# A change to a kernel

A Trainium2 kernel in Tile. Each change is traced through the code before it is run; then its result is given, and at the end why.

## The inputs

From the reference program:

~~~python
kernel_name = 'mk_adaln_d2_jaxref_r8_4d150e'
~~~

The reference program's inputs, by name, type and shape:

~~~text
L0_attn_x: float32 [4, 1024, 128]
L0_attn_qkv_w: float32 [384, 128]
L0_attn_out_w: float32 [128, 128]
L0_attn_out_b: float32 [128]
L0_ffn_router_w: float32 [8, 128]
L0_ffn_expert_w1: float32 [8, 512, 128]
L0_ffn_expert_b1: float32 [8, 512]
L0_ffn_expert_w2: float32 [8, 128, 512]
L0_ffn_expert_b2: float32 [8, 128]
L0_c: float32 [4, 128]
L0_wmod: float32 [128, 768]
L1_attn_in_proj_w: float32 [384, 128]
L1_attn_in_proj_b: float32 [384]
L1_attn_out_proj_w: float32 [128, 128]
L1_attn_out_proj_b: float32 [128]
L1_attn_Qp_w: float32 [64, 128]
L1_attn_Qp_b: float32 [64]
L1_attn_Kp_w: float32 [64, 128]
L1_attn_Kp_b: float32 [64]
L1_attn_Vp_w: float32 [128, 128]
L1_attn_Vp_b: float32 [128]
L1_attn_lam: float32 []
L1_attn_ff1_w: float32 [512, 128]
L1_attn_ff1_b: float32 [512]
L1_attn_ff2_w: float32 [128, 512]
L1_attn_ff2_b: float32 [128]
L1_attn_ln1_g: float32 [128]
L1_attn_ln1_b: float32 [128]
L1_attn_ln2_g: float32 [128]
L1_attn_ln2_b: float32 [128]
L1_ffn_Wr: float32 [128, 8]
L1_ffn_W1: float32 [8, 128, 512]
L1_ffn_b1: float32 [8, 512]
L1_ffn_W2: float32 [8, 512, 128]
L1_ffn_b2: float32 [8, 128]
L1_c: float32 [4, 128]
L1_wmod: float32 [128, 768]
~~~

## The kernel

This version passes the check below. Parts that the changes do not touch are left out, as marked.

~~~python
import math
from contextlib import ExitStack, nullcontext
import concourse.bass as bass
import concourse.tile as tile
from concourse import mybir
from concourse.masks import make_causal_mask, make_identity, make_upper_triangular
from concourse._compat import with_exitstack
F32 = mybir.dt.float32
AF = mybir.ActivationFunctionType
ALU = mybir.AluOpType
AX = mybir.AxisListType
PSUM = bass.MemoryType.PSUM
P = 128
B, T, C = 4, 1024, 128
NT = T // P
NH = T // 512
E, FF, NK = 8, 512, 4
H, DH, R = 16, 8, 64
G = 4
KK = int(T * 0.2)
CAP = int(T / E * 1.25)
PLACES = (640, CAP)
RUNS = (((0, 3), (3, 2)), ((0, 2),))
DEEP = (P, CAP // 2)
FAR = 65536.0
EPS = 1e-5
MASKED = -3.0e38
KEY_MIN, KEY_PAD, KEY_CHOSEN = -88.0, -1000.0, -2000.0
SEEK, AIM, DEV = 5, KK - 8, 0.8532
MID = float(T - (AIM + KK))
WIDE, STAY = 0.5, 0.85
# ... lines 32 to 37 stand in the diff
    nc = tc.nc
    order = ExitStack()
    order.enter_context(tc.manual_schedule())
    const = ctx.enter_context(tc.tile_pool(name="const", bufs=1))
    small = ctx.enter_context(tc.tile_pool(name="small", bufs=2))
    fs_ctx, a0_ctx, f0_ctx = ExitStack(), ExitStack(), ExitStack()
    fs = fs_ctx.enter_context(tc.tile_pool(name="fs", bufs=1))
    a0 = a0_ctx.enter_context(tc.tile_pool(name="a0", bufs=2))
    psb = order.enter_context(tc.tile_pool(name="big", bufs=2, space=PSUM))
    ps = order.enter_context(tc.tile_pool(name="ps", bufs=3, space=PSUM))
    psa = order.enter_context(tc.tile_pool(name="av", bufs=1, space=PSUM))
    def load(name, shape, src, eng=nc.sync, pool=const, **kw):
        t = pool.tile(shape, F32, name=name, **kw)
        eng.dma_start(out=t, in_=src)
        return t
    def rows_from(src, n):
        return src.rearrange("(o r) c -> o r c", o=1).to_broadcast([P, n, C])
    x = const.tile([P, B, NT, C], F32, name="x")
    def load_x(b):
        for h in range(2):
            t0 = b * T + h * 512
# ... lines 59 to 71 left out
    rows = load("rows", [P, len(ROWS), C], rows_from(a["rows"], len(ROWS)))
    row = {n: rows[:, k, :] for k, n in enumerate(ROWS)}
# ... lines 74 to 76 left out
    wm.append(load("wm1", [P, 6 * C], a["wmod1"], nc.sync, a0, bufs=1))
    ident = const.tile([P, P], F32, name="ident")
    make_identity(nc, ident)
    mhalf = const.tile([P, NT], F32, name="mhalf")
    nc.gpsimd.memset(mhalf, -0.5)
    causal = a0.tile([P, P], F32, name="causal", bufs=1)
    make_causal_mask(nc, causal, mask_val=MASKED)
    zero = a0.tile([P, 256], F32, name="zero", bufs=1)
    nc.gpsimd.memset(zero, 0.0)
    earlier = const.tile([P, P], F32, name="earlier")
    make_upper_triangular(nc, earlier, diag=False)
    ones = const.tile([P, P], F32, name="ones")
    nc.gpsimd.memset(ones, 1.0)
    halves = const.tile([P, NT], F32, name="halves")
    nc.gpsimd.memset(halves, 0.5)
# ... lines 92 to 105 stand in the diff
        w2 = wpool.tile([P, E, NK, C], F32, tag="w2", name=f"w2_{l}")
        for e in range(E):
            if l == 0:
                nc.sync.dma_start(out=w1[:, e], in_=a["w1_0"][:, e])
# ... lines 110 to 118 left out
    in_w = const.tile([P, 3, H, DH], F32, name="in_w")
    in_b = const.tile([P, 2], F32, name="in_b")
    o_w = const.tile([P, C], F32, name="o_w")
# ... lines 122 to 125 left out
    for g in range(G):
        for j in range(4):
            to, at = slice((4 * g + j) * DH, (4 * g + j + 1) * DH), slice(32 * j, 32 * j + DH)
            nc.sync.dma_start(out=o_w[to, :], in_=a["o_w"][at, g, :])
            nc.sync.dma_start(out=in_b[to, :], in_=a["in_b"][at, :, g])
    b1 = [load(f"b1_{l}", [P, E * NK], a[f"b1_{l}"]) for l in range(2)]
    v_b = load(
        "v_b", [P, H, DH],
        a["v_b"].rearrange("o (n d) -> o n d", d=32)[:, :, :DH].to_broadcast([P, H, DH]),
    )
    o_b = load("o_b", [P, C], a["o_w"][DH : DH + 1, 0, :].to_broadcast([P, C]))
    two_w = const.tile([P, 2, 2, R], F32, name="two_w")
    two_b = const.tile([P, 2], F32, name="two_b")
# ... lines 139 to 143 left out
    vp_w = load("vp_w", [P, C], a["vp_w"])
    ff1_w = load("ff1_w", [P, FF], a["ff1_w"])
    ff1_b = load("ff1_b", [P, NK], a["ff1_b"])
    ff2_w = load("ff2_w", [P, NK, C], a["ff2_w"])
# ... lines 148 to 153 stand in the diff
    ninth = const.tile([P, 1], F32, name="ninth")
    sig = const.tile([P, 1], F32, name="sig")
    osig = const.tile([P, 1], F32, name="osig")
    hscale = 1.0 / math.sqrt(DH)
    plus = const.tile([P, 1], F32, name="plus")
    gram2 = const.tile([R, 2, R], F32, name="gram2")
    weigh = const.tile([P, 3], F32, name="weigh")
    def constants():
        for e in range(E):
            nc.gpsimd.memset(base[0][:, e : e + 1], float(e * PLACES[0] + 1))
        nc.gpsimd.memset(flags, 0.0)
        yield "G", ("G", 1.0)
        for e in range(E):
# ... lines 167 to 173 stand in the diff
        )
        nc.vector.tensor_scalar_mul(in_b[:, 0:1], in_b[:, 0:1], hscale)
        nc.vector.tensor_scalar(osig, sig, -1.0, 1.0, ALU.mult, ALU.add)
        nc.vector.tensor_scalar_mul(o_b, o_b, sig)
        yield "G!", ("D", 0.8)
        nc.gpsimd.memset(plus[:R], 1.0)
        nc.gpsimd.memset(plus[R:], 0.0)
        nc.gpsimd.memset(gram2, 0.0)
        nc.gpsimd.memset(weigh, 0.0)
        nc.gpsimd.memset(weigh[R:, 0:1], 1.0)
        yield "G", ("G", 0.8)
        nc.gpsimd.tensor_copy(
            in_w.rearrange("p s n d -> p (s n) d"),
            spread.rearrange("p s g (j d) -> p (s g j) d", d=32)[:, :, :DH],
        )
        yield "", ("G", 1.0)
    cols = [const.tile([P, 6, B], F32, name=f"cols{l}") for l in range(2)]
    ga0 = a0.tile([P, B, C], F32, name="ga0", bufs=1)
# ... lines 192 to 194 left out
    gate_b = [gb0, brow1[:, :, 1, :]]
    sc = const.tile([P, 2, B], F32, name="sc")
    def columns(l):
        pc = ps.tile([P, 6, B], F32, tag="ms", name=f"pc{l}")
# ... lines 199 to 212 left out
    def modulated(l):
        columns(l)
        yield "D", ("P", 1.9), ("D", 1.0)
        cl = cols[l]
        if l == 0:
            todo = [
                ([cl[:, k, b : b + 1] for b in range(B)], t)
                for k, t in ((2, ga0), (4, ffn0[:, :, 0]), (3, ffn0[:, :, 1]), (5, gb0))
            ]
        else:
            todo = [([cl[:, k, b : b + 1] for k in (2, 5, 0, 1)], brow1[:, b]) for b in range(B)]
        for k, (src, to) in enumerate(todo):
            wide_ = a0.tile([P, 4, P], F32, tag="wide_", name=f"wide{l}{k}", bufs=1)
            for i, c in enumerate(src):
                nc.vector.tensor_copy(wide_[:, i, :], c.to_broadcast([P, P]))
            yield "", ("D", 0.7)
            pr = ps.tile([P, 4, C], F32, tag="ms", name=f"prm{l}{k}")
            for i in range(4):
                nc.tensor.matmul(pr[:, i, :], lhsT=wide_[:, i, :], rhs=ident, start=True, stop=True)
            nc.scalar.copy(to, pr)
            yield "D", ("P", 1.1), ("A", 0.6)
            if l == 0 and k == 0:
                for b in range(B):
                    nc.vector.tensor_mul(vo_g[:, b, :], vo_w, ga0[:, b, :])
                    nc.vector.tensor_mul(gob[:, b, :], row["out_b"], ga0[:, b, :])
                yield "D", ("D", 2.8)
# ... lines 239 to 242 left out
    def normalized(dst, src, name):
        n = src.shape[1]
        st = small.tile([P, n, 6], F32, tag="ln_st", name=f"st_{name}", bufs=1)
# ... lines 246 to 263 left out
    def spend(*ops, after=None, shared=False, free=free, banks=banks):
        t = free["P"] if after is None else after
        last = ""
        for e, us in ops:
# ... lines 268 to 276 left out
            last = e
# ... lines 278 to 296 left out
    class Part:
# ... lines 298 to 312 left out
        def may(self, n):
# ... lines 314 to 365 left out
        while any(not p.over for p in parts):
# ... lines 367 to 374 left out
    def fours(h):
        return slice(4 * h, 4 * h + 4)
    def normal(dst, src, name, hs=(0, 1)):
        kind = name[:2].replace("0", "1")
        its = [4 * h + k for h in hs for k in range(4)]
        at = slice(its[0], its[-1] + 1)
# ... lines 381 to 401 left out
    def by_gpsimd(op, t, r, hs=(0, 1)):
        for h in hs:
            op(t[:, fours(h), :], t[:, fours(h), :], r(h))
    def rows_of(r, n=NT):
        return r.unsqueeze(1).to_broadcast([P, n, C])
    def transposed(dst, src, ps, name, scale=None, shift=None):
        for h in range(NH):
            pt = ps.tile([P, 4, P], F32, tag="ms", name=f"pt_{name}{h}")
# ... lines 410 to 418 left out
    def routed(l, b, hT, wgt, wgtT, pool, ps, places=None, hs=(0, 1)):
        n = 4 * len(hs)
        behind = l == 0 and b % 2 or hs == (1,)
        before_more = l == 0 and b % 2 == 0 or hs == (0,)
        pl = ps.tile([P, NT, E], F32, tag="ms", name=f"pl{l}{b}")
        pl = pl[:, :n]
        for i in range(n):
            t0 = (4 * hs[0] + i) * P
# ... lines 427 to 483 left out
            pp = ps.tile([P, NT, E], F32, tag="ms", name=f"pp{b}")[:, :n]
# ... lines 485 to 492 left out
        if places is not None:
            into, outof, both = places
            full = new("r_full", [P, NT, E])
            nc.vector.tensor_scalar(full, pp, PLACES[l] - 0.5, FAR, ALU.is_ge, ALU.mult)
            nc.vector.tensor_tensor(full, full, chosen, ALU.mult)
            nc.vector.tensor_tensor(
                lg, pp, base[l].unsqueeze(1).to_broadcast([P, n, E]), ALU.add
            )
            nc.vector.tensor_tensor(lg, lg, full, ALU.add)
            nc.vector.tensor_tensor(lg, lg, chosen, ALU.mult)
            yield "D", ("D", 1.5)
            at = new("r_at", [P, NT, 2])
            nc.vector.tensor_reduce(at[:, :, 0], lg, AX.X, ALU.max)
            nc.vector.tensor_reduce(at[:, :, 1], lg, AX.X, ALU.add)
            nc.vector.tensor_tensor(at[:, :, 1], at[:, :, 1], at[:, :, 0], ALU.subtract)
            nc.vector.tensor_tensor(lg, lg, wide(at[:, :, 0]), ALU.is_equal)
            nc.vector.tensor_tensor(lg, lg, wgt, ALU.mult)
            yield "D", ("D", 1.0)
            nc.vector.tensor_reduce(both[:, :, 0], lg, AX.X, ALU.add)
# ... lines 512 to 521 stand in the diff
        for h in range(NH):
            pw = ps.tile([P, 4, P], F32, tag="ms", name=f"pw{l}{b}{h}")
            for k in range(4):
                nc.tensor.transpose(pw[:E, k, :], wgt[:, 4 * h + k, :], ident)
# ... lines 526 to 529 left out
    def experts(l, w1, w2, act, run=""):
        with tc.tile_pool(name=f"ffn{l}{run}", bufs=2) as fp, tc.tile_pool(
            name=f"ffn_ps{l}{run}", bufs=2, space=PSUM
        ) as ps, tc.tile_pool(name=f"ffn_ps1{l}{run}", bufs=1, space=PSUM) as ps1:
            b2 = load(f"b2_{l}{run}", [E, C], a[f"b2_{l}"], nc.sync, fp, bufs=1)
            hTs, wgts, wgtTs = [], [], []
            for b in range(B):
                xn = fp.tile([P, NT, C], F32, tag="xn", name=f"xn{l}{b}")
                normalized(xn, x[:, b], f"f{l}{b}")
                hT = fp.tile([P, T], F32, tag="hT", bufs=B, name=f"hT{l}{b}")
# ... lines 540 to 563 left out
                py = ps.tile([P, 4, C], F32, tag="py", name=f"py{l}{b}{h}{e}")
# ... lines 565 to 575 left out
            def begin(b, h):
                acc = fp.tile([P, 4, C], F32, tag="acc", name=f"acc{l}{b}{h}")
                pb = ps1.tile([P, 4, C], F32, tag="pb", name=f"pb{l}{b}{h}")
                for i in range(4):
                    t0 = (4 * h + i) * P
# ... lines 581 to 586 left out
            def end(b, h, acc):
                xs = x[:, b, 4 * h : 4 * h + 4, :]
                nc.gpsimd.tensor_mul(acc, acc, rows_of(gate_b[l][:, b, :], 4))
                nc.gpsimd.tensor_add(xs, xs, acc)
                if l == 1:
                    t0 = b * T + h * 512
                    nc.sync.dma_start(
                        out=out[t0 : t0 + 512].rearrange("(i p) c -> p i c", p=P), in_=xs
                    )
            pending = None
            for b in range(B):
                for h in range(NH):
                    acc = begin(b, h)
                    for e in range(E):
                        hid = up(b, h, e)
                        if pending is not None:
                            down(*pending[:5])
                            if pending[2] == E - 1:
                                end(pending[0], pending[1], pending[4])
                        pending = (b, h, e, hid, acc)
# ... lines 607 to 617 stand in the diff
                xh = xn[:, fours(h), :]
                nc.vector.tensor_tensor(xh, xh, rows_of(ffn0[:, b, 0, :], 4), ALU.mult)
                nc.vector.tensor_tensor(xh, xh, rows_of(ffn0[:, b, 1, :], 4), ALU.add)
                yield "D" if h == 0 else "", ("D", 1.4)
            if b:
                yield (lambda: b - 1 in queued), sends0[b - 1].finish
        hT = turn()
        for h in hs:
            pt = ps.tile([P, 4, P], F32, tag="ms", name=f"ptf{l}{b}{h}")
            for k in range(4):
                nc.tensor.transpose(pt[:, k, :], xn[:, 4 * h + k, :], ident)
            pt = pt.rearrange("p k t -> p (k t)")
            if l == 0:
                nc.scalar.copy(hT[:, half(h)], pt)
            else:
                nc.scalar.activation(
                    hT[:, half(h)], pt, AF.Identity,
                    bias=cols[l][:, 3, b : b + 1], scale=cols[l][:, 4, b : b + 1],
                )
            yield "!" if h != hs[-1] else "", ("P", 1.1), ("A", 0.7)
# ... lines 638 to 657 stand in the diff
                )
                tc.declare_no_dep(to.ins, group=f"sent{l}{q}", reason="places differ")
# ... lines 660 to 690 stand in the diff
            e, _, m = u
            if k0 == 0:
                hids[u] = fp.tile([P, NK, most * p], F32, tag="hid", name=f"hid{l}{q}")
            ph = psb.tile([P, 2, 512], F32, tag="big", name=f"ph{l}{q}")
            for k in range(k0, k0 + 2):
                nc.tensor.matmul(
                    ph[:, k - k0, : m * p], lhsT=w1[:, e, k * P : (k + 1) * P],
                    rhs=hss[u][:, : m * p], start=True, stop=True,
                )
            for k in range(k0, k0 + 2):
                nc.scalar.activation(
                    hids[u][:, k, : m * p], ph[:, k - k0, : m * p], act,
                    bias=b1[l][:, e * NK + k : e * NK + k + 1],
                )
        def down(u):
            e, _, m = u
            py = ps.tile([P, m, C], F32, tag="ms", name=f"py{l}{q}")
            for i in range(m):
                for k in range(NK):
                    nc.tensor.matmul(
                        py[:p, i, :], lhsT=hids[u][:, k, i * p : (i + 1) * p],
                        rhs=w2[:, e, k, :], start=(k == 0), stop=(k == NK - 1),
# ... lines 713 to 719 stand in the diff
        for i in range(len(units) + 2):
            if i < len(units):
                u = units[i]
                if i + 2 < len(units):
                    load(units[i + 2])
                pt, hs = shift(u)
                if l:
                    nc.vector.tensor_scalar(
# ... lines 728 to 733 stand in the diff
            if 1 <= i <= len(units):
                u = units[i - 1]
                for k0 in range(0, NK, 2):
                    up(u, k0)
                    us = u[2] * p / 512.0
                    yield "A!" if k0 == 0 else "!", ("P", 2.1 * us), ("A", 0.45 + 0.75 * us)
# ... lines 740 to 749 stand in the diff
                y_of[i] = ys(i)
                for k, y in enumerate(y_of[i]):
# ... lines 752 to 760 stand in the diff
            if i >= 2:
                j = i - 2
# ... lines 763 to 787 stand in the diff
    sg = small.tile([P, 2, B], F32, name="sg")
    nc.scalar.activation(sg, cT, AF.Sigmoid)
    nc.scalar.activation(sig, lam, AF.Sigmoid)
    nc.vector.tensor_mul(sc, sg, cT)
    fold = []
    for k in range(3):
        pt = ps.tile([P, P], F32, tag="ms", name=f"ptw{k}")
        nc.tensor.transpose(pt, qkv[:, k * C : (k + 1) * C], ident)
        fold.append(a0.tile([P, C], F32, name=f"fold{k}", bufs=1))
        nc.vector.tensor_copy(fold[k], pt)
    qk_w = a0.tile([P, C], F32, name="qk_w", bufs=1)
    vo_w = a0.tile([P, C], F32, name="vo_w", bufs=1)
    for lhs, rhs, dst, scale in (
        (fold[0], fold[1], qk_w, 1.0 / math.sqrt(C)), (fold[2], out_w, vo_w, 1.0)
    ):
        pq = ps.tile([P, C], F32, tag="ms", name="pfold")
# ... lines 804 to 808 left out
    def begin0(b):
        xn = a0.tile([P, NT, C], F32, name="xn", bufs=1)
        yield from normal(xn, x[:, b], "a0")
        hT = a0.tile([P, T], F32, name="hT")
        for h in range(NH):
            pt = ps.tile([P, 4, P], F32, tag="ms", name="pta0")
# ... lines 815 to 823 left out
            pq = ps.tile([P, 512], F32, tag="ms", name="pqa0")
# ... lines 825 to 828 left out
        for h in range(NH):
            pv = ps.tile([P, 4, C], F32, tag="ms", name="pva0")
            for k in range(4):
                t0 = (4 * h + k) * P
# ... lines 833 to 856 left out
    def turned0(b, qt, pr):
        prT = a0.tile([P, NT, P], F32, name="prT")
        for k0 in range(0, qt + 1, 4):
            k1 = min(qt + 1, k0 + 4)
            pt = ps.tile([P, 4, P], F32, tag="ms", name="pt0")
# ... lines 862 to 870 left out
    def attended0(b, qt, prT, z):
# ... lines 872 to 879 left out
        nc.vector.scalar_tensor_tensor(xt, pa, rz, xt, ALU.mult, ALU.add)
        spend(("P", (qt + 1) * 0.27), ("D", 0.6))
    before = tc.dram_tile([B, P, NT * C], F32, name="before")
    def sent0(b):
        nc.sync.dma_start(out=before[b], in_=x[:, b].rearrange("p i c -> p (i c)"))
        xn = fs.tile([P, NT, C], F32, tag="xns", name=f"xns{b}", bufs=2)
        def turn():
            return fs.tile([P, T], F32, tag="hTs", name=f"hTs{b}")
        yield from sent_out(0, b, xn, turn, fs)
    tiles = [(b, qt) for b in range(B) for qt in (0, 7, 1, 6, 2, 5, 3, 4)]
    first = Part(modulated(0))
    begins0 = [Part(begin0(b), 18.8, 8 * b - 6.0, 8 * b - 1.0) for b in range(B)]
    sends0 = [Part(sent0(b), 47.5, 8 * b + 9.1, 8 * b + 12.0) for b in range(B)]
# ... lines 893 to 899 stand in the diff
    for _ in range(2):
        begins0[0].go()
    first.finish()
    begins0[0].finish()
    scored, turns = {}, {}
    def slot(n):
        for _ in range(6):
            may = [p for p in beside if p.first <= n and p.fits(0.3 if p in begins0 else 1.0, 1.5)]
            most = max(may, key=lambda p: p.lag(n), default=None)
            if most is None or most.lag(n) <= 0.0:
                return
            most.go()
# ... lines 912 to 923 left out
    drain(beside[len(begins0) + len(sends0) :] + sends0[:2])
    works0 = [
        Part(worked_on(0, q, w1_0, w2_0, b2r0, AF.Gelu, f0), after=[sends0[2 * q + 1]])
# ... lines 927 to 931 left out
    def attention(general):
        with tc.tile_pool(name=f"a1{general}", bufs=1) as ap, ExitStack() as wp_ctx:
# ... lines 934 to 944 left out
            st = {}
            def turned(dst, src, hs=(0, 1)):
                for h in hs:
                    pt = ps.tile([P, 4, P], F32, tag="ms", name="pt1")
# ... lines 949 to 952 left out
            last = None if general else B - 1
# ... lines 954 to 962 left out
                    pq = ps.tile([P, 512], F32, tag="ms", name="pqg")
# ... lines 964 to 980 left out
            def project(b, u):
                yield until(begins[b], "near", b)
                if u >= 2:
                    assert ("qk", u - 1) in st[b]
                g = u % 4
                if b == last:
                    qg, kg, cs = qgs[u % 2], kgs[(0, 2, 1)[u % 3]], half(u // 4)
                else:
                    qg, kg, cs = qgs[u % 2], kgs[u % 2], slice(0, T)
                for s, to, cs in ((1, kg, slice(0, T)), (0, qg, cs)):
                    for j in range(4):
                        n = (4 * g + j) * DH
                        nc.sync.dma_start(
                            out=to[32 * j : 32 * j + DH, cs], in_=qk[b][s, n : n + DH, cs]
                        )
                st[b]["qk", u] = qg, kg
                yield "", ("-", 4.0)
            def begin(b):
# ... lines 999 to 1005 stand in the diff
                    yield "", ("G", 2.5)
                hT = o["hT"] = ap.tile([P, T], F32, tag="hT1", name="hT1")
                yield from turned(hT, h_)
                for h in range(NH):
                    pv = ps.tile([P, 4, C], F32, tag="ms", name="pvh")
                    for k in range(4):
                        t0 = (4 * h + k) * P
                        nc.tensor.matmul(
                            pv[:, k, :], lhsT=hT[:, t0 : t0 + P], rhs=in_w[:, 2].rearrange("p n d -> p (n d)"), start=True, stop=True
                        )
                    pv = pv.rearrange("p k (n d) -> p k n d", d=DH)
                    vb = v_b.unsqueeze(1)
                    if h == 0:
                        nc.vector.tensor_tensor(
                            v_first[b % 2][:, :, :DH], pv[:, 0], v_b, ALU.add
# ... lines 1021 to 1038 left out
                        pq = ps.tile([P, 512], F32, tag="ms", name="pq1")
# ... lines 1040 to 1047 left out
                for h in range(NH):
                    pv = ps.tile([P, 4, C], F32, tag="ms", name="pv1")
                    for k in range(4):
                        t0 = (4 * h + k) * P
# ... lines 1052 to 1067 left out
                pn = ps.tile([P, NT, R], F32, tag="ms", name="pkn")
# ... lines 1069 to 1079 left out
                pg = ps.tile([R, R + 1], F32, tag="ms", name="pg")
# ... lines 1081 to 1091 left out
                    pu = ps.tile([P, 512], F32, tag="ms", name="pu")
# ... lines 1093 to 1100 left out
                pe = ps.tile([P, NT, 3], F32, tag="ms", name="pe")
# ... lines 1102 to 1142 left out
            def ended(b, qt, ex, z):
                if "sp" not in st[b] and (b or not general):
                    yield over(ends[b - 1] if b else gets0[-1])
                if "sp" not in st[b]:
                    st[b]["sp"] = ap.tile([P, NT, C], F32, tag="sp", name="sp")
                exT = wp.tile([P, NT, P], F32, name="exT", bufs=1)
                for h in range(NH):
                    pt = ps.tile([P, 4, P], F32, tag="ms", name="ptk")
# ... lines 1151 to 1155 left out
                po = ps.tile([P, C + 1], F32, tag="ms", name="po1")
# ... lines 1157 to 1313 left out
                pt = ps.tile([P, 4, P], F32, tag="ms", name="ptm")
# ... lines 1315 to 1324 left out
            def maxima(b, g, h):
# ... lines 1326 to 1329 left out
                for q in range(4):
                    t0 = (4 * h + q) * P
# ... lines 1332 to 1349 left out
                pw = ps.tile([P, 512], F32, tag="ms", name="pw")
# ... lines 1351 to 1355 left out
            def values(b, g, h, k, part):
# ... lines 1357 to 1363 left out
                for j in range(4):
                    if k:
                        v = v_more[b % 2][:, k - 1, 4 * g + j, :]
                        to = pav[32 * j : 32 * j + DH + 1, cs]
                    else:
                        v = v_first[b % 2][:, 4 * g + j, :]
                        to = pav[32 * j : 32 * j + 32, cs]
                    nc.tensor.matmul(
                        to, lhsT=v, rhs=pr[:, j, cs], start=(k == 0),
# ... lines 1373 to 1380 left out
            def divided(b, g, h, raw):
                if (g, h) == (0, 0):
                    st[b]["cn"] = ap.tile([P, NT, G, 4, DH], F32, tag="cn", name="cn")
                pr = ps.tile([P, 4, P], F32, tag="ms", name="pr")
# ... lines 1385 to 1394 left out
            def end(b, hs=(0, 1)):
                o = st[b]
                h_, sp = o["h_"], o["sp"]
# ... lines 1398 to 1405 left out
                for h in hs:
                    pdn = ps.tile([P, 4, C], F32, tag="ms", name="pdn")
                    for k in range(4):
                        t0 = (4 * h + k) * P
# ... lines 1410 to 1425 left out
                for q in range(2 * hs[0], 2 * hs[-1] + 2):
                    hid = ap.tile([P, NK, 256], F32, name="hid1")
                    for k0 in range(0, NK, 2):
                        ph = ps.tile([P, 2, 256], F32, tag="ms", name="ph1")
# ... lines 1430 to 1440 left out
                    pf = ps.tile([P, 2, C], F32, tag="ms", name="pf")
# ... lines 1442 to 1448 left out
                    nc.vector.tensor_tensor(xs, pf, xs, ALU.add)
                    yield "!" if q < 2 * hs[-1] + 1 else "D", ("P", 1.8), ("D", 0.45)
                yield from normal(sp, x1, f"l2{b}", hs)
                for t in (row["ln2_g"], row["ln2_b"], brow1[:, b, 0, :]):
                    op = nc.gpsimd.tensor_add if t is row["ln2_b"] else nc.gpsimd.tensor_mul
                    by_gpsimd(op, sp, lambda _: rows_of(t, 4), hs)
                    yield "", ("G", 1.25 * len(hs))
                by_gpsimd(nc.gpsimd.tensor_add, x[:, b], lambda h: sp[:, fours(h), :], hs)
                yield "", ("G", 1.25 * len(hs))
            units = [(b, g, h) for b in range(B) for g in range(G) for h in range(NH)]
            if last:
                units[8 * last :] = [(last, g, h) for h in range(NH) for g in range(G)]
            steps = [(*u, k) for u in units for k in range(NT)]
            per = len(steps) // B
            begins, ends, projects, tops, sends = {}, {}, {}, {}, {}
# ... lines 1464 to 1470 stand in the diff
                yield from sends_of(b, (h,))
            for b in range(B):
                n = b * per
                begins[b] = Part(begin(b), 49.0, n - 45, n - 18)
                for g in range(G):
# ... lines 1476 to 1493 stand in the diff
                elif b < B -  1:
                    parts = [
                        Part(looked(b, 0), 106.0, n - 2, n + 51),
                        Part(looked(b, 1), 106.0, n + 20, n + 62),
# ... lines 1498 to 1505 stand in the diff
                    if b == last:
                        ends[b, f].after = [part]
            sides = [*begins.values(), *projects.values(), *tops.values(), *ends.values()]
# ... lines 1509 to 1512 left out
            def between(n):
                for _ in range(10):
                    may = [p for p in urgent + sides if p.may(n)]
                    now = outlook()
                    worth, best = max(((p.worth(n, now), -i) for i, p in enumerate(may)), default=(0, 0))
                    if worth <= 0.0:
                        return
                    best = may[-best]
                    best.go()
# ... lines 1522 to 1533 left out
            with tc.manual_schedule() if general else nullcontext():
                if general:
                    begins[0].finish()
                else:
                    ys = ap.tile([P, NT, C], F32, tag="sp", name="ys0")
# ... lines 1539 to 1545 stand in the diff
                        begins[b].after = [gets0[b]]
                    sides += gets0[2:]
                    early = Part(prologue(), after=[begins[0], projects[0, 0]])
                    projects[0, 0].after = [begins[0]]
# ... lines 1550 to 1558 left out
                for n, (b, g, h, k) in enumerate(steps):
# ... lines 1560 to 1562 left out
                    for j0 in (0, 2):
# ... lines 1564 to 1569 left out
                        if n % per == 0 and n and j0:
# ... lines 1571 to 1573 left out
                        if b == last and n % per == per // 2 and j0:
# ... lines 1575 to 1578 left out
                for f in range(len(parts)):
                    tops[B - 1, f].finish()
                finish(urgent)
                wp_ctx.close()
# ... lines 1583 to 1597 stand in the diff
            nc.sync.dma_start(out=x[:, b].rearrange("p i c -> p (i c)"), in_=before[b])
        with tc.tile_pool(name="w0g", bufs=1) as wpool:
            w1, w2 = expert_weights(0, wpool)
            experts(0, w1, w2, AF.Gelu, "g")
        with tc.tile_pool(name="bigg", bufs=2, space=PSUM) as psb, tc.tile_pool(
            name="psg", bufs=3, space=PSUM
        ) as ps, tc.tile_pool(name="avg", bufs=1, space=PSUM) as psa:
            attention(1)
        with tc.tile_pool(name="w1g", bufs=1) as wpool:
            w1, w2 = expert_weights(1, wpool)
            experts(1, w1, w2, AF.Relu, "g")
def _laid_out(i):
    import numpy as np
    f = {k: np.asarray(v) for k, v in i.items()}
    def heads(w):
        w = w.reshape(G, 4, DH, *w.shape[1:])
        p = np.zeros((G, 4, 32, *w.shape[3:]), w.dtype)
# ... lines 1615 to 1675 left out
~~~

## The check

Each version is built for the chip and then run in the instruction-level simulator with its race detector on. The run must end, and the outputs must be finite and agree with the reference within bounds. A version can fail by a data race, a semaphore race, a deadlock, NaN or inf, wrong values, a read of memory that it has not written, or a refusal by the build. The simulator fills memory that was never written with NaN and refuses most reads of bytes that still belong to an earlier tile. Tile gives a tile its slot at its first write; tiles of one tag take their slots in the order in which the code first writes them, while other ready work may be reordered; a deadlock over slots is found when the kernel is built. The race detector takes semaphore waits and drains, with what follows from them, as order. Queue order serves between TensorE's matmuls and transposes, except in the row-tile case below; on another engine it does not order a compute instruction's write after an earlier compute instruction's read, whatever the distance. It also counts as data races, when nothing orders them, two engines on one PSUM bank and 32-partition quadrant, reads included; two matmuls from different row tiles of one tiling mode into one bank and quadrant; and two Pool instructions in which different Q7 cores both read or both write the same 16 partitions, the cores being counted from each operand's start partition. A wait on an engine's compute instruction covers its earlier compute instructions. Most reads of SBUF or PSUM bytes last written under another tensor's name are refused, padding included.

## Change 1, to the kernel above

~~~diff
--- before.py
+++ after.py
@@ -32,6 +32,7 @@
 GROUPS, SOON, EARLY_P, EARLY, AHEAD = 3, 0.5, -0.3, -0.1, 0.03
 LOST, LATE = 0.2, 0.5
 TAX_A, TAX_D = (0.4, 3), (1.5, 2)
+LAST = (16, 16, 32, 1, 33, 14, 60, 34, 47, 60)
 ROWS = ["out_b", "vp_b", "ff2_b", "ln1_g", "ln1_b", "ln2_g", "ln2_b"]
 @with_exitstack
 def kernel_body(ctx: ExitStack, tc: tile.TileContext, a: dict, out: bass.AP):
@@ -92,14 +93,21 @@
     sent, done = [], []
     for l, n in enumerate(PLACES):
         of = range(B if l else B // 2)
-        sent.append([tc.dram_tile([E * n, C], F32, name=f"sent{l}{b}") for b in of])
-        done.append([tc.dram_tile([E * n, C], F32, name=f"done{l}{b}") for b in of])
+        sent.append([tc.dram_tile([E * n, C + l], F32, name=f"sent{l}{b}") for b in of])
+        done.append([tc.dram_tile([2 * T if l else E * n, C], F32, name=f"done{l}{b}") for b in of])
+    nowhere = a0.tile([P, 2, C + 1], F32, name="nowhere", bufs=1)
+    nc.gpsimd.memset(nowhere, 0.0)
+    nc.gpsimd.memset(nowhere[:, :, C:], FAR)
+    def fill(t, with_):
+        w = t.shape[0] // (2 * P)
+        nc.sync.dma_start(
+            out=t.rearrange("(p n r) c -> p n (r c)", p=P, n=w),
+            in_=with_.unsqueeze(1).to_broadcast([P, w, 2 * t.shape[1]]),
+        )
     def empty(l, b):
-        n = E * PLACES[l] * C // (P * 256)
-        nc.sync.dma_start(
-            out=sent[l][b].rearrange("(p n r) c -> p n (r c)", p=P, n=n),
-            in_=zero.unsqueeze(1).to_broadcast([P, n, 256]),
-        )
+        fill(sent[l][b], nowhere.rearrange("p r c -> p (r c)") if l else zero)
+        if l:
+            fill(done[l][b], zero)
     empty(0, 0)
     def expert_weights(l, wpool):
         w1 = wpool.tile([P, E, FF], F32, tag="w1", name=f"w1_{l}")
@@ -148,6 +156,8 @@
     for b in range(B):
         empty(1, b)
     place = const.tile([P, 4, 8], F32, name="place")
+    whole = a0.tile([P, NT], mybir.dt.int32, name="whole", bufs=1)
+    goes = const.tile([P, 2, NT], F32, name="goes")
     base = [const.tile([P, E], F32, name=f"base{l}") for l in range(2)]
     flags = const.tile([P, 2, B, NT], F32, name="flags")
     qk = [tc.dram_tile([2, P, T], F32, name=f"qk{b}") for b in range(B)]
@@ -167,7 +177,11 @@
             nc.gpsimd.memset(base[1][:, e : e + 1], float(e * PLACES[1] + 1))
         for k in range(8):
             nc.gpsimd.memset(place[:, :, k : k + 1], float(k))
-        yield "", ("G", 1.5)
+        nc.gpsimd.iota(whole, pattern=[[P, NT]], base=0, channel_multiplier=1)
+        yield "D", ("G", 1.8)
+        nc.vector.tensor_copy(goes[:, 0], whole)
+        nc.vector.tensor_scalar_add(goes[:, 1], goes[:, 0], float(T))
+        yield "", ("D", 0.4)
     def more_constants():
         nc.vector.tensor_reduce(
             ninth, ident.rearrange("p (j d) -> p j d", d=32)[:, :, DH], AX.X, ALU.add
@@ -512,10 +526,10 @@
             nc.vector.tensor_reduce(both[:, :, 1], wgt, AX.X, ALU.add)
             nc.vector.tensor_tensor(both[:, :, 1], both[:, :, 1], both[:, :, 0], ALU.subtract)
             nc.vector.tensor_scalar(into, at, 1.0, None, ALU.subtract)
-            nc.vector.tensor_scalar(
-                outof, at, float(E * PLACES[l]), 1.0, ALU.min, ALU.subtract
-            )
             if l == 0:
+                nc.vector.tensor_scalar(
+                    outof, at, float(E * PLACES[l]), 1.0, ALU.min, ALU.subtract
+                )
                 nc.vector.tensor_reduce(flags[:, 1, b, :], full, AX.X, ALU.max)
             yield "", ("D", 1.0)
             return
@@ -607,11 +621,13 @@
             down(*pending)
             end(pending[0], pending[1], pending[4])
     told = {}
+    done_by = {}
     sent_by = {}
     queued = set()
     def of(l, b):
         return b if l else b // 2
     def sent_out(l, b, xn, turn, fp, hs=(0, 1)):
+        xn_full, xn = xn, xn[:, :, :C]
         yield from normal(xn, x[:, b], f"f{l}", hs)
         if l == 0:
             for h in range(NH):
@@ -638,20 +654,26 @@
         wgt = fp.tile([P, NT, E], F32, tag="wgt", name=f"wgt{l}{b}")
         into = fp.tile([P, NT, 2], mybir.dt.int32, tag="into", name=f"into{l}{b}", bufs=2)
         if (l, b) not in told:
-            outof = const.tile([P, NT, 2], mybir.dt.int32, name=f"outof{l}{b}")
+            outof = None if l else const.tile([P, NT, 2], mybir.dt.int32, name=f"outof{l}{b}")
             told[l, b] = outof, const.tile([P, NT, 2], F32, name=f"both{l}{b}")
         its = slice(4 * hs[0], 4 * hs[-1] + 4)
-        there = [t[:, its] for t in (into, *told[l, b])]
+        there = [t and t[:, its] for t in (into, *told[l, b])]
         yield from routed(l, b, hT, wgt[:, its], None, fp, ps, there, hs)
         if l == 0:
             queued.add(b)
         q = of(l, b)
-        for i in range(its.start, its.stop):
-            for k in range(2):
+        if l == 0:
+            turns_ = [((i, k) for k in range(2)) for i in range(NT)]
+        else:
+            turns_ = [((i + d, k) for d in range(2)) for k in range(2) for i in range(its.start, its.stop, 2)]
+        for turn_ in turns_:
+            for i, k in turn_:
+                if l and i == its.start:
+                    nc.gpsimd.tensor_copy(xn_full[:, its, C], goes[:, k, its])
                 to = nc.gpsimd.indirect_dma_start(
                     out=sent[l][q][:],
                     out_offset=bass.IndirectOffsetOnAxis(ap=into[:, i, k : k + 1], axis=0),
-                    in_=xn[:, i, :],
+                    in_=xn_full[:, i, :],
                     in_offset=None,
                     bounds_check=E * PLACES[l] - 1,
                     oob_is_err=False,
@@ -660,31 +682,31 @@
                 tc.add_to_no_dep_group(f"sent{l}{q}", to.ins)
                 sent_by.setdefault((l, q), []).append(to.ins)
             yield "", ("G", 2.6)
+    def behind(reads, writes, reason):
+        for to in writes:
+            tc.add_manual_dep(
+                reads.ins, to.name,
+                mybir.DependencyInfo(mybir.DependencyClass.Sync, mybir.DependencyReason.DATA),
+                reason=reason,
+            )
     def worked_on(l, q, w1, w2, b2r, act, fp):
         n, p = PLACES[l], DEEP[l]
         units = [(e, i0, m) for e in range(E) for i0, m in RUNS[l]]
         most = max(m for _, m in RUNS[l])
-        gots, hss, hids = {}, {}, {}
+        gots, hss, hids, gos = {}, {}, {}, {}
         def at(u, t):
             e, i0, m = u
             return t[l][q][e * n + i0 * p : e * n + (i0 + m) * p].rearrange("(m p) c -> p m c", p=p)
         def load(u):
             m = u[2]
-            gots[u] = fp.tile([P, most, C], F32, tag="got", bufs=4, name=f"got{l}{q}")
+            gots[u] = fp.tile([P, most, C + l], F32, tag="got", bufs=4, name=f"got{l}{q}")
             got = nc.sync.dma_start(out=gots[u][:p, :m], in_=at(u, sent))
-            for to in sent_by[l, q]:
-                tc.add_manual_dep(
-                    got.ins, to.name,
-                    mybir.DependencyInfo(
-                        mybir.DependencyClass.Sync, mybir.DependencyReason.DATA
-                    ),
-                    reason="a place that any of them may have filled",
-                )
+            behind(got, sent_by[l, q], "a place that any of them may have filled")
         def shift(u):
             m = u[2]
             pt = ps.tile([P, m, p], F32, tag="ms", name=f"ptg{l}{q}")
             for i in range(m):
-                nc.tensor.transpose(pt[:, i, :], gots[u][:p, i, :], ident[:p, :p])
+                nc.tensor.transpose(pt[:, i, :], gots[u][:p, i, :C], ident[:p, :p])
             hss[u] = fp.tile([P, most * p], F32, tag="hs", name=f"hs{l}{q}")
             return pt, hss[u][:, : m * p]
         def up(u, k0):
@@ -713,7 +735,21 @@
                     )
             y = fp.tile([P, most, C], F32, tag="y", name=f"y{l}{q}", bufs=3)
             nc.vector.tensor_tensor(y[:p, :m], py[:p], rows_of(b2r[:, e, :], m)[:p], ALU.add)
-            nc.sync.dma_start(out=at(u, done), in_=y[:p, :m])
+            if l == 0:
+                nc.sync.dma_start(out=at(u, done), in_=y[:p, :m])
+                return
+            for i in range(m):
+                to = nc.gpsimd.indirect_dma_start(
+                    out=done[l][q][:],
+                    out_offset=bass.IndirectOffsetOnAxis(ap=gos[u][:p, i : i + 1], axis=0),
+                    in_=y[:p, i, :],
+                    in_offset=None,
+                    bounds_check=2 * T - 1,
+                    oob_is_err=False,
+                )
+                tc.declare_no_dep(to.ins, group=f"done{l}{q}", reason="rows differ")
+                tc.add_to_no_dep_group(f"done{l}{q}", to.ins)
+                done_by.setdefault(q, []).append(to.ins)
         load(units[0])
         load(units[1])
         yield "", ("-", 2.5)
@@ -728,6 +764,8 @@
                         hs, pt.rearrange("c m p -> c (m p)"), cols[1][:, 4, q : q + 1],
                         cols[1][:, 3, q : q + 1], ALU.mult, ALU.add,
                     )
+                    gos[u] = fp.tile([P, most], mybir.dt.int32, tag="go", bufs=4, name=f"go{q}")
+                    nc.vector.tensor_copy(gos[u][:p, : u[2]], gots[u][:p, : u[2], C])
                 else:
                     nc.vector.tensor_copy(hs, pt.rearrange("c m p -> c (m p)"))
                 yield "A!", ("P", 0.25 * u[2]), ("D", 0.15 + u[2] * p * 0.0011)
@@ -740,10 +778,10 @@
             if i >= 2:
                 u = units[i - 2]
                 down(u)
-                yield "!", ("P", 1.07 * u[2]), ("D", 0.15 + 0.13 * u[2])
+                yield "!", ("P", 1.07 * u[2]), ("D", 0.15 + 0.13 * u[2]), ("G", 1.3 * u[2] * l)
         yield "", ("-", 3.0)
-    def fetched(l, b, ys):
-        outof, both = told[l, b]
+    def fetched(b, ys):
+        outof, both = told[0, b]
         y_of = {}
         for i in range(NT + 2):
             if i < NT:
@@ -752,9 +790,9 @@
                     nc.gpsimd.indirect_dma_start(
                         out=y,
                         out_offset=None,
-                        in_=done[l][of(l, b)][:],
+                        in_=done[0][b // 2][:],
                         in_offset=bass.IndirectOffsetOnAxis(ap=outof[:, i, k : k + 1], axis=0),
-                        bounds_check=E * PLACES[l] - 1,
+                        bounds_check=E * PLACES[0] - 1,
                         oob_is_err=False,
                     )
                 spend(("G", 2.1))
@@ -763,25 +801,49 @@
                 acc, y1 = y_of[j]
                 nc.scalar.mul(acc, acc, both[:, j, 0:1])
                 nc.vector.scalar_tensor_tensor(acc, y1, both[:, j, 1:2], acc, ALU.mult, ALU.add)
-                nc.vector.tensor_tensor(acc, acc, gate_b[l][:, b, :], ALU.mult)
+                nc.vector.tensor_tensor(acc, acc, gate_b[0][:, b, :], ALU.mult)
                 nc.vector.tensor_tensor(x[:, b, j, :], x[:, b, j, :], acc, ALU.add)
-                if l and j % 4 == 3:
-                    t0 = b * T + (j - 3) * P
-                    nc.sync.dma_start(
-                        out=out[t0 : t0 + 512].rearrange("(i p) c -> p i c", p=P),
-                        in_=x[:, b, j - 3 : j + 1, :],
-                    )
             yield "DG!", ("-", 2.1), ("D", 1.0 if i >= 2 else 0.0)
+    def taken_in(b, fp):
+        both = told[1, b][1]
+        ys = {}
+        for h in range(NH):
+            for k in range(2):
+                y = ys[h, k] = fp.tile([P, 4, C], F32, tag="ys", bufs=4, name=f"ys{k}")
+                t0 = k * T + h * 512
+                got = nc.sync.dma_start(
+                    out=y, in_=done[1][b][t0 : t0 + 512].rearrange("(i p) c -> p i c", p=P)
+                )
+                behind(got, done_by[b], "a row that any of them may have filled")
+        yield "", ("-", 3.0)
+        for h in range(NH):
+            y0, y1 = ys[h, 0], ys[h, 1]
+            for i in range(4):
+                j = 4 * h + i
+                nc.scalar.mul(y0[:, i], y0[:, i], both[:, j, 0:1])
+                nc.vector.scalar_tensor_tensor(
+                    y0[:, i], y1[:, i], both[:, j, 1:2], y0[:, i], ALU.mult, ALU.add
+                )
+                if i % 2 == 0:
+                    continue
+                at = slice(j - 1, j + 1)
+                yy = y0[:, i - 1 : i + 1]
+                nc.vector.tensor_tensor(yy, yy, rows_of(gate_b[1][:, b, :], 2), ALU.mult)
+                nc.vector.tensor_tensor(x[:, b, at], x[:, b, at], yy, ALU.add)
+                yield "D!", ("A", 0.8), ("D", 1.6)
+            t0 = b * T + h * 512
+            nc.sync.dma_start(
+                out=out[t0 : t0 + 512].rearrange("(i p) c -> p i c", p=P),
+                in_=x[:, b, fours(h)],
+            )
     def feed_forward(rest):
         with tc.tile_pool(name="w1", bufs=1) as wpool, tc.tile_pool(name="f1", bufs=2) as fp:
             w1, w2 = expert_weights(1, wpool)
             b2r = load("b2r1", [P, E, C], rows_from(a["b2_1"], E), nc.sync, wpool)
-            def ys(i):
-                return [fp.tile([P, C], F32, tag="ys", bufs=8, name=f"ys{k}") for k in range(2)]
             works, gets = [], []
             for b in range(B):
                 works.append(Part(worked_on(1, b, w1, w2, b2r, AF.Relu, fp), after=works[-1:]))
-                gets.append(Part(fetched(1, b, ys), after=[works[b], *gets[-1:]]))
+                gets.append(Part(taken_in(b, fp), after=[works[b], *gets[-1:]]))
             works[0].ready = free["P"] + 25.0
             works[B - 1].after.append(rest[-1])
             drain([*rest, works[B - 1], gets[B - 1], *gets[:-1], *works[:-1]])
@@ -893,7 +955,7 @@
     for b in range(2, B):
         sends0[b].after = [sends0[b - 2]]
     beside = [*begins0, *sends0]
-    beside += [Part(constants(), 2.5, 0.0, 3.0), Part(more_constants(), 3, 20.0, 28.0), Part(modulated(1), 12.5, 3.0, 9.0)]
+    beside += [Part(constants(), 3.2, 0.0, 3.0), Part(more_constants(), 3, 20.0, 28.0), Part(modulated(1), 12.5, 3.0, 9.0)]
     for _ in range(3):
         begins0[0].go()
     first.go()
@@ -999,7 +1061,8 @@
                 o = st[b] = {}
                 if b >= 2:
                     yield over(ends[b - 2])
-                h_ = o["h_"] = ap.tile([P, NT, C], F32, tag="h_", bufs=3, name="h_")
+                o["h_full"] = ap.tile([P, NT, C + 1], F32, tag="h_", bufs=3, name="h_")
+                h_ = o["h_"] = o["h_full"][:, :, :C]
                 yield from normal(h_, x[:, b], f"a1{b}")
                 for op, k in ((nc.gpsimd.tensor_mul, 3), (nc.gpsimd.tensor_add, 2)):
                     by_gpsimd(op, h_, lambda _: rows_of(brow1[:, b, k, :], 4))
@@ -1464,7 +1527,7 @@
             def sends_of(b, hs=(0, 1)):
                 def turn():
                     return ap.tile([P, T], F32, tag="x1T", name="hTf")
-                yield from sent_out(1, b, st[b]["h_"], turn, ap, hs)
+                yield from sent_out(1, b, st[b]["h_full"], turn, ap, hs)
             def end_of_half(b, h):
                 yield from end(b, (h,))
             def sends_of_half(b, h):
@@ -1476,18 +1539,18 @@
                     projects[b, g] = Part(project(b, g), 1.0, n + 16 * g - 16, n + 16 * g - 15)
                 if b == last:
                     for h in range(NH):
-                        to = n + 34.0 + 32 * h
-                        ends[b, h] = Part(end_of_half(b, h), 36.0, to, to + 12)
+                        to = n + LAST[7]
+                        ends[b, h] = Part(end_of_half(b, h), 36.0, to, n + LAST[8])
                         sends[b, h] = Part(
-                            sends_of_half(b, h), 26.0, to + 12, to + 25, [ends[b, h]]
+                            sends_of_half(b, h), 26.0, n + LAST[8], n + LAST[9], [ends[b, h]]
                         )
                     for u in range(1, 8):
                         to = n + 8 * u - 13
                         projects[b, u] = Part(project(b, u), 1.0, to, to + 1)
                 else:
-                    ends[b] = Part(end(b), 72.0, n + per + 0.5, n + per + 22)
+                    ends[b] = Part(end(b), 72.0, n + per + 0.5, n + per + (22 if b + 1 != last else LAST[0]))
                     sends[b] = Part(
-                        sends_of(b), 41.0, n + per + 30, n + per + 52, [ends[b]]
+                        sends_of(b), 41.0, n + per + (30 if b + 1 != last else LAST[1]), n + per + (52 if b + 1 != last else LAST[2]), [ends[b]]
                     )
                 if general:
                     parts = [Part(every(b), NT * 80.0, n, n +  per -  1)]
@@ -1498,8 +1561,8 @@
                     ]
                 else:
                     parts = [
-                        Part(looked(b, 0), 106.0, n + 1, n + 33),
-                        Part(looked(b, 1), 106.0, n + 6, n + 58),
+                        Part(looked(b, 0), 106.0, n + LAST[3], n + LAST[4]),
+                        Part(looked(b, 1), 106.0, n + LAST[5], n + LAST[6]),
                     ]
                 for f, part in enumerate(parts):
                     tops[b, f] = part
@@ -1539,7 +1602,7 @@
                     for b in range(B):
                         gets0.append(
                             Part(
-                                fetched(0, b, lambda i: [ys[:, 2 * (i % 4) + k, :] for k in range(2)]),
+                                fetched(b, lambda i: [ys[:, 2 * (i % 4) + k, :] for k in range(2)]),
                                 10, 8.0 * b - 16.0, 8.0 * b - 6.0, [works0[b // 2], *gets0[-1:]],
                             )
                         )
@@ -1583,15 +1646,15 @@
                 if general:
                     ends[B - 1].finish()
                 else:
+                    worst = small.tile([P, 1], F32, name="worst")
+                    nc.vector.tensor_reduce(worst, flags, AX.XYZ, ALU.max)
+                    nc.vector.tensor_scalar(worst, worst, 0.0, None, ALU.not_equal)
+                    pf = ps.tile([1, 1], F32, tag="ms", name="pfl")
+                    nc.tensor.matmul(pf, lhsT=worst, rhs=ones[:, 0:1], start=True, stop=True)
+                    nc.vector.tensor_scalar(again, pf, 0.5, None, ALU.is_gt)
                     feed_forward([ends[last, 0], sends[last, 0], ends[last, 1], sends[last, 1]])
+    again = const.tile([1, 1], mybir.dt.int32, name="again")
     attention(0)
-    again = const.tile([1, 1], mybir.dt.int32, name="again")
-    worst = small.tile([P, 1], F32, name="worst")
-    nc.vector.tensor_reduce(worst, flags, AX.XYZ, ALU.max)
-    nc.vector.tensor_scalar(worst, worst, 0.0, None, ALU.not_equal)
-    pf = ps.tile([1, 1], F32, tag="ms", name="pfl")
-    nc.tensor.matmul(pf, lhsT=worst, rhs=ones[:, 0:1], start=True, stop=True)
-    nc.vector.tensor_scalar(again, pf, 0.5, None, ALU.is_gt)
     order.close()
     with tc.If(nc.values_load(again, min_val=0, max_val=1) > 0):
         for b in range(B):
~~~

### Trace

1. Hunks in order.
- `LAST` holds ten timing numbers.
- `sent[1]` becomes [1280, 129] and `done[1]` becomes [2048, 128]. `nowhere` [P, 2, 129] is new in `a0`. `fill` is new and `empty` is rewritten.
- `whole` (int32, `a0`) and `goes` (const) are new, written by iota, a copy and an add.
- `outof` is kept for l == 0 only.
- `sent_out` slices `xn` from `xn_full`, iterates `turns_`, and copies `goes` into column C.
- `behind` replaces the inline manual dependency. `got` is C + l wide, with indices in `gos` (tag `go`, bufs 4).
- `down` scatters into `done[1]` for l = 1. `fetched` serves layer 0 only, and `taken_in` reads `done[1]` plainly.
- `h_full` is [P, NT, C+1]. Part windows move, and the `again` computation moves before `feed_forward`.

2. Shapes in `fill`. For `sent[0]`, 5120 rows give w = 20, r = 2 and a row of 256, which matches `zero`. For `sent[1]`, 1280 rows give w = 5, r = 2 and 258, and `nowhere` flattened is 2 x 129 = 258. For `done[1]`, 2048 rows give w = 8, r = 2 and 256. The counts agree. `nowhere` is covered by `memset(nowhere, 0.0)`, and its column C then becomes 65536, so an empty place carries an index beyond `bounds_check=2 * T - 1`.

3. Does `goes` hold the right rows? `pattern=[[P, NT]]` with `channel_multiplier=1` gives 128*i + p. For i = 0, p = 0 that is 0; for i = 7, p = 127 it is 1023. `goes[:, 1]` adds 1024, up to 2047. These are exact in fp32 and agree with the read `t0 = k * T + h * 512` in `taken_in`. `constants()` is in `beside` with a window that opens at 0.0, far ahead of layer 1.

4. Which (i, k) do the scatters really use? The layer 0 line is `turns_ = [((i, k) for k in range(2)) for i in range(NT)]`. Each list element is a generator expression, not a tuple or a list. A generator evaluates its first iterable, `range(2)`, at creation, but its body `(i, k)` only when it is consumed. `i` is the comprehension's variable, one cell shared by all eight generators. They are consumed by `for turn_ in turns_: for i, k in turn_:`, after the comprehension has ended with i = 7.
- First trip: (7, 0), (7, 1), where (0, 0), (0, 1) was meant.
- Middle trip, the fourth: (7, 0), (7, 1) again.
- Last trip: (7, 0), (7, 1).
The outer loop's target `i` is a different variable, in `sent_out`'s scope, so assigning it does not reach the cell.

5. Could something bind `i` early? There is no default argument and no `list(...)` around the generator. The brackets make the outer list only. The suspicion stands.

6. Layer 1 by hand: `[((i + d, k) for d in range(2)) for k in range(2) for i in range(its.start, its.stop, 2)]`. Here both `i` and `k` are late. With hs = (0, 1), the final values are i = 6, k = 1, so all eight generators yield (6, 1), (7, 1). With hs = (0,), its = 0..3 and all four yield (2, 1), (3, 1). With hs = (1,), they yield (6, 1), (7, 1).

7. Consequence for layer 0 ordering. For b = 0, sixteen `indirect_dma_start` calls go out on the Pool queue. Eight of them use `into[:, 7, 0:1]` and eight use `into[:, 7, 1:2]`, all into `sent[0][0]`. Calls 1, 3, 5, ... therefore write the same DRAM rows. What orders them? `tc.declare_no_dep(to.ins, group=f"sent{l}{q}", reason="places differ")` and `add_to_no_dep_group` remove Tile's write-after-write edges. The stated reason, that places differ, was true when each (i, k) occurred once. Now it is false.
The Trainium skill's DMA page says that two DMAs on the same engine and queue are not ordered in their writes and that only the completion semaphore orders them. No wait on the earlier scatter is printed between call 1 and call 3. Both merely read `into` and `xns`, and two reads need no edge. Identical data does not make the writes ordered. For rows that `into` places inside 5120, this is an unordered write/write pair on the same bytes.

8. Could reuse of a DMA semaphore lane order them? There are eight software DMA lanes and the duplicates are two calls apart, so nothing printed makes the third wait for the first. How the detector names an indirect DMA's bytes is not printed. The unchanged form scattered into the same tensor without edges and passed, which fits a check of the real rows; an exemption of the declared group would fit too.

9. Consequence for layer 0 values. Token tiles 0..6 are never sent, so their places keep the zeros of `empty`. `fetched` still gathers for all eight tiles through `outof`, so seven of eight tiles receive an expert's response to zero input. That is finite but wrong, and it enters `x`.

10. Consequence for column C in layer 1. The only writer is `nc.gpsimd.tensor_copy(xn_full[:, its, C], goes[:, k, its])` under `if l and i == its.start`. Starts are 0 or 4, while i takes only 6, 7 or 2, 3. The condition is never true. `h_` is `h_full[:, :, :C]`, and `normal` is handed only that slice. The scatter's `in_=xn_full[:, i, :]` then reads 129 columns, the last never written under this name: a read of unwritten or stale bytes. It comes after layer 0's scatters in time.

11. Remaining places. `gos` has bufs 4 and is used two trips later, which fits. `gots[u][..., C]` is read before `got` turns over four loads later. The index copy float to int32 is on VectorE, SBUF to SBUF, which is legal. `done_by[b]` is filled before `taken_in` runs through `after=[works[b], ...]`, and `behind` adds the waits for the reads. `fill(done[1])` against the scatters is left to Tile's tracking, since the fill is outside the group. `again` is a const tile allocated before `attention(0)` and written only in the non-general path; its PSUM tile `pfl` takes an `ms` slot. `LAST` only shifts Part windows. None of these precedes step 7.

12. Weighing. The late-bound `i` is certain on every schedule, so a pass is very unlikely. It is met first in layer 0, as repeated scatters to the same `sent00` rows with their edges removed. The unwritten column C follows in layer 1, and wrong values would remain if neither were reported. The forecast is a data race between the repeated layer 0 scatters, with the layer 1 unwritten read as the main alternative if the detector exempts the group.

Verdict before the run: it fails with a data race (chance of passing: 3 in 100).

### Result

The version failed with a data race.

~~~text
RaceCondition: Single-core race (core 0)
WRITE(sent00_131) without proper synchronization with prior op WRITE(sent00_131) that updates DMASW0_49 to 16, but this WRITE only waited on DMASW0_49 >= 0. Both are SDMA packets (numbered per (queue, engine) ring, over the whole run, in the order their producers registered them): prior is packet #0 on SWDGE queue 0 (qPoolDynamic) engine 0; current is packet #2 on SWDGE queue 0 (qPoolDynamic) engine 0: same ring (engine 0), but no packet from #0 up to (not including) #2 carries DMB or WB, and a bit on the later packet itself orders nothing before it. Remedy: DMB or WB on the earlier packet (or [cut]
Prior Instruction I-1251 :  PL DMACopy wait:S[DVE_49]>=275 out=[dt.float32@sent00_131_set:[[128, 5120], [1, 128]]] in=[dt.float32@xns0_801_set+896:[[1024, 128], [1, 128]], dt.int32@into00_1043_set+14:[[16, 128], [1, 1]], R[Pool_val_5119_1249]] queue=qPoolDynamic mode=Copy oob_is_err=False cce_op=AluOpType.bypass single_packet=False ant_dge_precooked=False  update:S[DMASW0_49]+=16
Current Instruction I-1278 :  PL DMACopy out=[dt.float32@sent00_131_set:[[128, 5120], [1, 128]]] in=[dt.float32@xns0_801_set+896:[[1024, 128], [1, 128]], dt.int32@into00_1043_set+14:[[16, 128], [1, 1]], R[Pool_val_5119_1276]] queue=qPoolDynamic mode=Copy oob_is_err=False cce_op=AluOpType.bypass single_packet=False ant_dge_precooked=False  update:S[DMASW2_49]+=16
~~~

## Trying a fix

Step 4 found this fault. The message's prior I-1251 and current I-1278 are its (7, 0) twice: both read `xns0_801_set+896`, which is 7 * 128, and `into00_1043_set+14`, which is 7 * 2 + 0. Step 6 names the same slip in the layer 1 line. The message's remedy text is cut.

~~~diff
--- before.py
+++ after.py
@@ -664,7 +664,7 @@
         q = of(l, b)
         if l == 0:
-            turns_ = [((i, k) for k in range(2)) for i in range(NT)]
+            turns_ = [[(i, k) for k in range(2)] for i in range(NT)]
         else:
-            turns_ = [((i + d, k) for d in range(2)) for k in range(2) for i in range(its.start, its.stop, 2)]
+            turns_ = [[(i + d, k) for d in range(2)] for k in range(2) for i in range(its.start, its.stop, 2)]
         for turn_ in turns_:
             for i, k in turn_:
~~~

Inner lists bind `i` and `k` at once, so each pair occurs once and `places differ` is true again. Layer 1 now meets `i == its.start` once per `k`, so column C is written before its scatters. No space or instruction count grows. The new risk is what the first race hid: the scatter into `done[1]` and the rewrite of column C for `k` = 1, both of which seem ordered. A pass is likely. Chance of passing: 82 in 100.

The patched version passed the check.

The pass bears out the cause, and the done scatter and column C rewrite raise no second fault; the patched version was not run on a chip. The patch cures the fault by making the pairs distinct again. It adds no ordering edge between the layer 0 scatters and gives up no part of the change. The layer 1 line was not tested alone. The forecast's "No space or instruction count grows" is false: the `tensor_copy` under `if l and i == its.start` is now issued once per `k`.

## Why change 1 failed

The deciding rule is in the Trainium skill's DMA page: one queue does not order two writes of the same bytes, and a kernel author's order is a wait on the earlier DMA's completion. The passing kernel removed the same edges, but there each (i, k) occurred once, so the places differed.

A chip would be harmed (not run). The repeated writes carry equal data, but token tiles 0 to 6 are never sent in layer 0, so the outputs come out wrong.

The trace in hindsight. The forecast before the run was right, by the real cause. Step 4 decided it by binding `i` at consumption, and step 7 followed that to repeated scatters without edges; the pairs of step 6 also recount correctly. Step 8 left open whether the detector exempts the declared group; the failing run settles that it does not. Step 11 left `fill(done[1])` to unseen tracking; the failing run stops too early to test it, and the patched version passes with it. The second faults, missing tiles in step 9 and the unwritten column C in step 10, are not shown by the failing run. The patched version has neither, because its lists take every i, including `its.start`.

To carry over. When a loop is rewritten as a list of generator expressions consumed later, work out which outer variables each body reads late. Then check that operations whose ordering edges were removed as touching different places still touch different bytes, or are ordered by a wait.
